# A change to a kernel

A Trainium2 kernel in raw Bass. Each change is traced through the code before it is run; then its result is given, and at the end why.

## The kernel

This version passes the check below. Parts that the changes do not touch are left out, as marked.

~~~python
from contextlib import ExitStack
import concourse.bass as bass
from concourse import mybir
F32 = mybir.dt.float32
F32R = mybir.dt.float32r
ALU = mybir.AluOpType
ACT = mybir.ActivationFunctionType
AX = mybir.AxisListType
def metaformer_kernel(nc, x, w_d, w_u, w_r, w_l, router_w, router_b, expert_w, expert_b, out):
    B, C, H, W = x.shape
    TAPS = w_d.shape[-1]
    E = expert_w.shape[0]
    P = 2 * C
    HP, WP = H // 2, W // 2
    SH = TAPS // 2 + 1
    SHIFTS = [0, -1, 1, -2, 2]
    TAPE = TAPS + 1
    G = 2
    BG = B // G
    REG = B * W
    NV, NH = BG * WP, HP * BG
    CH = 4
    BC = B // CH
    NC = REG // CH
    TN = 128
    TILES = -(-REG // TN)
    TAIL = REG - (TILES - 1) * TN
    NG = TILES * 2
    BIG = 1.0e30
    ctx = ExitStack()
    with ctx:
        def sb(name, shape, dt=F32):
            return ctx.enter_context(nc.sbuf_tensor(name, shape, dt))
        def sem(name):
            return ctx.enter_context(nc.semaphore(name))
# ... lines 36 to 39 left out
        parts = sb("parts", [P, 2 * 2 * REG], F32R)
        nwv = SH * P
        vw = parts[:, 0:4 * nwv].rearrange("p (k l s m) -> p k l s m", k=2, l=2, s=SH)
        NPAD = BG * (WP + 2)
        carry = parts[:, 4 * nwv:4 * nwv + 2 * G * NPAD].rearrange("p (l g b w) -> p l g b w", l=2, g=G, b=BG)
        tok = parts[:, :].rearrange("p (s l n) -> p s l n", s=2, l=2)
        NSM = NG * E
        scratch = sb("scratch", [P, 2 * E * P + 9 * NSM])
# ... lines 48 to 50 left out
        gated = scratch[:, 0:2 * E * P].rearrange("p (a e m) -> p a e m", a=2, e=E)
        sm = scratch[:, 2 * E * P:].rearrange("p (k n e) -> p k n e", k=9, e=E)
        logit, hit, first, rest, second, gate1, gate2 = (sm[:, k] for k in range(7))
        gate = [sm[:, 7], sm[:, 8]]
        late = sb("late", [P, REG])
        hw = late[:, 0:2 * nwv].rearrange("p (k s m) -> p k s m", k=2, s=SH)
        logit_c = late[0:2 * E, :]
        kbuf = sb("kbuf", [P, G, HP, BG])
        sq = sb("sq", [P, 2, NC])
        lnv = sb("lnv", [P, 2, NC])
        rstd = sb("rstd", [P, 2, NC])
        xn = sb("xn", [P, 1, NC])
        ident = sb("ident", [P, P])
        mean_w = sb("mean_w", [P, P])
        center_w = sb("center_w", [P, P])
        eps_c = sb("eps_c", [P, 2])
        rank_w = sb("rank_w", [P, NG, E])
        ew = sb("ew", [P, E * C + E])
        eb = sb("eb", [P, E * C + E])
        em = sb("em", [P, 2, E * C], F32R)
        rm_f = sb("rm_f", [P, P])
        rm = sb("rm", [P, 2, P], F32R)
        best = sb("best", [P, 6, NG])
        banks = [ctx.enter_context(nc.psum_tensor(f"bank{i}", [P, 512], F32)) for i in range(8)]
        CONV = [0, 1]
        CEN, VAR = [2, 3], [4, 5]
        OUTS = [[0, 1], [2, 3]]
        TCEN, AUX = 4, 5
        SUM = [6, 7]
        s_wraw = sem("s_wraw")
        s_eraw = sem("s_eraw")
        s_x = [sem("s_x0"), sem("s_x1")]
# ... lines 83 to 91 left out
        s_em = sem("s_em")
# ... lines 93 to 107 left out
        s_t = sem("s_t")
        s_d2 = sem("s_d2")
        s_sq2 = sem("s_sq2")
        s_v2 = sem("s_v2")
        s_ln2 = sem("s_ln2")
        s_r2 = sem("s_r2")
        s_xn2 = sem("s_xn2")
        s_th = sem("s_th")
        s_tl = sem("s_tl")
        s_lg = sem("s_lg")
        s_lc = sem("s_lc")
        s_lt = sem("s_lt")
        s_sm = sem("s_sm")
        s_ex = sem("s_ex")
        s_p = sem("s_p")
        s_g = sem("s_g")
        s_ps = sem("s_ps")
        s_y = sem("s_y")
        s_o = sem("s_o")
        s_out = sem("s_out")
        block = ctx.enter_context(nc.Block())
        def pair_view(dram, j, q):
            return dram.rearrange("b c (j q) w -> q j c b w", q=2)[q, j]
        @block.sync
        def _(sp):
            def load(j, slot):
                for q in range(2):
                    sp.dma_start(x_in[q * C:(q + 1) * C, slot], pair_view(x, j, q)).then_inc(s_x[slot], 16)
            load(0, 0)
            load(1, 1)
            with sp.Fori(1, HP // 2) as i:
                for slot in range(2):
                    sp.wait_ge(s_d, 2 * CH * i - CH + CH * slot)
                    load(2 * i + slot, slot)
            for slot in range(2):
                sp.wait_ge(s_d, CH * (HP - 1 + slot))
                load(slot, slot)
            def store(j):
                sp.wait_ge(s_o, 2 + TILES * (j + 1))
                for q in range(2):
                    sp.dma_start(pair_view(out, j, q), cols[q * C:(q + 1) * C, j]).then_inc(s_out, 16)
            with sp.Fori(0, HP // 2 - 1) as i:
                for slot in range(2):
                    sp.wait_ge(s_t, CH * (2 * i + slot + 1))
                    load(2 * i + slot + 2, slot)
                    store(2 * i + slot)
            store(HP - 2)
            store(HP - 1)
            sp.wait_ge(s_out, HP * 32)
        @block.gpsimd
        def _(pool):
            nc.gpsimd.memset(ident[:, :], 0.0).then_inc(s_id0, 1)
            pool.wait_ge(s_id0, 1)
            nc.gpsimd.affine_select(out=ident[:, :], in_=ident[:, :], compare_op=ALU.not_equal, fill=1.0,
                                    base=0, pattern=[[-1, P]], channel_multiplier=1).then_inc(s_id, 1)
            def residual(j, slot, c):
                t = cols[:, j, c * BC:(c + 1) * BC]
                nc.gpsimd.tensor_tensor(t, t, x_in[:, slot, c * BC:(c + 1) * BC], ALU.add).then_inc(s_t, 1)
            def pair_sums(n, par):
                pool.wait_ge(s_g, 2 * n + 2 + 4)
                nc.gpsimd.tensor_tensor(gated[:, par, 0:4], gated[:, par, 0:4], gated[:, par, 4:8], ALU.add).then_inc(s_ps, 1)
                pool.wait_ge(s_ps, 2 * n + 1)
                nc.gpsimd.tensor_tensor(gated[:, par, 0:2], gated[:, par, 0:2], gated[:, par, 2:4], ALU.add).then_inc(s_ps, 1)
            def region(j, slot, tiles, tokens, nj, nslot, visit):
                for p in range(TILES):
                    if tokens and p in (0, 1, 3, 5):
                        if p == 0:
                            pool.wait_ge(s_x[nslot], 32 * (HP // 2 + visit))
                        residual(nj, nslot, (p + 1) // 2)
                    if tiles:
                        pair_sums(TILES * j + p, (TILES * slot + p) % 2)
            for g in range(G):
                pool.wait_ge(s_cb[g], 2 * W - 2)
            region(None, None, False, True, 0, 0, 1)
            region(0, 0, True, True, 1, 1, 1)
            with pool.Fori(1, HP // 2) as i:
                region(2 * i - 1, 1, True, True, 2 * i, 0, i + 1)
                region(2 * i, 0, True, True, 2 * i + 1, 1, i + 1)
            region(HP - 1, 1, True, False, None, None, None)
        SMN = 19
        NCST = 4 + E + 2 + 1
        @block.scalar
        def _(act):
# ... lines 191 to 270 left out
            def copy_back(u, w):
                for g in range(G):
                    act.wait_ge(s_k[g], u + 1)
                    act.activation(cols[:, :, g * BG:(g + 1) * BG, w], kbuf[:, g], ACT.Copy).then_inc(s_cb[g], 1)
# ... lines 275 to 279 left out
            def norm_square(j, c):
                act.wait_ge(s_d2, CH * j + c + 1)
                act.activation(sq[:, 0], banks[TCEN][:, 0:NC], ACT.Square).then_inc(s_sq2, 1)
            def norm_std(j, c):
                n = CH * j + c
                act.wait_ge(s_v2, n + 1)
                act.wait_ge(s_xn2, n)
                act.activation(lnv[:, 0], banks[AUX][:, 0:NC], ACT.Ln, bias=eps_c[:, 1:2]).then_inc(s_ln2, 1)
                act.wait_ge(s_ln2, n + 1)
                act.activation(rstd[:, 0], lnv[:, 0], ACT.Exp, scale=-0.5).then_inc(s_r2, 1)
            def round_tokens(j, slot, c):
                act.wait_ge(s_xn2, CH * j + c + 1)
                act.activation(tok[:, slot, 0, c * NC:(c + 1) * NC], xn[:, 0], ACT.Identity,
                               bias=1.0).then_inc(s_th, 1)
            def take_logits(j, c):
                act.wait_ge(s_lg, CH * j + c + 1)
                act.activation(logit_c[:, c * NC:(c + 1) * NC], banks[AUX][0:2 * E, 0:NC], ACT.Copy).then_inc(s_lc, 1)
            def exponential(j):
                act.wait_ge(s_sm, SMN * j + 12)
                act.activation(best[:, 3], best[:, 2], ACT.Exp).then_inc(s_ex, 1)
            def tokens(j, slot, reused):
                for c in range(CH):
                    if c == 0:
                        norm_square(j, 0)
                        norm_std(j, 0)
                        if reused:
                            act.wait_ge(s_p, 2 * TILES * (j - 1))
                    round_tokens(j, slot, c)
                    if c < CH - 1:
                        norm_square(j, c + 1)
                    take_logits(j, c)
                    if c < CH - 1:
                        norm_std(j, c + 1)
                exponential(j)
            tokens(0, 0, False)
            tokens(1, 1, False)
            with act.Fori(1, HP // 2) as i:
                for slot in range(2):
                    tokens(2 * i + slot, slot, True)
        @block.vector
        def _(dve):
            nc.vector.memset(best[:, :, :], 0.0).then_inc(s_xn, 2)
            nc.vector.memset(tape, 0.0).then_inc(s_tape0, 1)
            nc.vector.memset(parts[:, 4 * nwv:4 * nwv + 2 * G * NPAD].bitcast(F32), 0.0).then_inc(s_tape0, 1)
            nc.vector.memset(rm_f[:, :], 0.0).then_inc(s_g, 4)
            nc.vector.memset(lnv[:, 0, 0:1], 0.0).then_inc(s_o, 2)
            nc.vector.memset(lnv[:, 0, 1:2], 0.0).then_inc(s_tra, 1)
            for g in range(G):
                nc.vector.memset(lnv[:, 1, g:g + 1], 0.0).then_inc(s_cb[g], 1)
            for q in range(2):
                for a in range(2):
# ... lines 331 to 363 left out
            dve.wait_ge(s_eraw, 6 * 16)
            nc.vector.tensor_tensor(ew[:, 0:E * C], ew[:, 0:E * C], banks[0][:, 0:E * C], ALU.subtract).then_inc(s_em, 1)
            nc.vector.tensor_tensor(ew[:, E * C:], ew[:, E * C:], banks[1][:, 0:E], ALU.subtract).then_inc(s_em, 1)
            dve.wait_ge(s_em, 2)
            nc.vector.scalar_tensor_tensor(ew[:, :], eb[:, :], 1.0 / C, ew[:, :], ALU.mult, ALU.add).then_inc(s_em, 1)
            dve.wait_ge(s_em, 3)
            dve.wait_ge(s_g, 4)
            nc.vector.tensor_copy(em[:, 0], ew[:, 0:E * C]).then_inc(s_em, 1)
            for q in range(2):
                nc.vector.tensor_copy(rm_f[q * C:(q + 1) * C, q * E:(q + 1) * E], ew[q * C:(q + 1) * C, E * C:]).then_inc(s_em, 1)
            dve.wait_ge(s_em, 6)
            nc.vector.tensor_tensor(em[:, 1], ew[:, 0:E * C], em[:, 0].bitcast(F32), ALU.subtract).then_inc(s_em, 1)
            nc.vector.tensor_copy(rm[:, 0], rm_f[:, :]).then_inc(s_em, 1)
            dve.wait_ge(s_em, 8)
            nc.vector.tensor_tensor(rm[:, 1], rm_f[:, :], rm[:, 0].bitcast(F32), ALU.subtract).then_inc(s_em, 1)
            for g in range(G):
                dve.wait_ge(s_h[g], 1)
                nc.vector.tensor_tensor(carry[:, 1, g, :, 1:WP + 1], rows[:, 0, g * BG:(g + 1) * BG],
                                        carry[:, 0, g, :, 1:WP + 1].bitcast(F32),
                                        ALU.subtract).then_inc(s_l[g], 1)
            def down_step(t, g, between):
                row = rows[:, t, g * BG:(g + 1) * BG]
# ... lines 386 to 425 left out
            PM = 2 * G
# ... lines 427 to 467 left out
            def flat(j):
                return cols[:, j].rearrange("p b w -> p (b w)")
            def normalise(j, c):
                n = CH * j + c
                dve.wait_ge(s_r2, n + 1)
                if c > 0:
                    dve.wait_ge(s_tl, n)
                nc.vector.tensor_tensor(xn[:, 0], banks[TCEN][:, 0:NC], rstd[:, 0], ALU.mult).then_inc(s_xn2, 1)
            def second_part(j, slot, c):
                dve.wait_ge(s_th, CH * j + c + 1)
                nc.vector.scalar_tensor_tensor(tok[:, slot, 1, c * NC:(c + 1) * NC], xn[:, 0], 1.0,
                                               tok[:, slot, 0, c * NC:(c + 1) * NC].bitcast(F32),
                                               ALU.add, ALU.subtract).then_inc(s_tl, 1)
            def spread(v):
                return v.unsqueeze(2).to_broadcast([P, NG, E])
            m1, m2, gap, ex, den, idx = (best[:, k] for k in range(6))
            def softmax_steps(j, slot):
                v = nc.vector
                return [
                    lambda: v.tensor_copy(logit, banks[AUX][:, 0:NSM].rearrange("p (n e) -> p n e", e=E)),
                    lambda: v.tensor_reduce(m1, logit, AX.X, ALU.max),
                    lambda: v.tensor_tensor(hit, logit, spread(m1), ALU.is_equal),
                    lambda: v.tensor_tensor(hit, hit, rank_w[:, :, :], ALU.mult),
                    lambda: v.tensor_reduce(idx, hit, AX.X, ALU.max),
                    lambda: v.tensor_tensor(first, rank_w[:, :, :], spread(idx), ALU.is_equal),
                    lambda: v.scalar_tensor_tensor(rest, first, -BIG, logit, ALU.mult, ALU.add),
                    lambda: v.tensor_reduce(m2, rest, AX.X, ALU.max),
                    lambda: v.tensor_tensor(hit, rest, spread(m2), ALU.is_equal),
                    lambda: v.tensor_tensor(hit, hit, rank_w[:, :, :], ALU.mult),
                    lambda: v.tensor_reduce(idx, hit, AX.X, ALU.max),
                    lambda: v.tensor_tensor(gap, m2, m1, ALU.subtract),
                    lambda: v.tensor_tensor(second, rank_w[:, :, :], spread(idx), ALU.is_equal),
                    lambda: v.tensor_scalar(den, ex, 1.0, None, ALU.add),
                    lambda: v.reciprocal(m1, den),
                    lambda: v.tensor_tensor(gate1, first, spread(m1), ALU.mult),
                    lambda: v.scalar_tensor_tensor(gate2, second, 1.0, spread(ex), ALU.mult, ALU.mult),
                    lambda: v.tensor_tensor(gate2, gate2, spread(m1), ALU.mult),
                    lambda: v.tensor_tensor(gate[slot], gate1, gate2, ALU.add),
                ]
            def softmax(j, slot, lo, hi):
                steps = softmax_steps(j, slot)
                for k in range(lo, hi):
                    if k == 0:
                        dve.wait_ge(s_lt, j + 1)
                    elif k == 13:
                        dve.wait_ge(s_ex, j + 1)
                    if k > 0:
                        dve.wait_ge(s_sm, SMN * j + k)
                    steps[k]().then_inc(s_sm, 1)
            def gate_tile(j, slot, p, before):
                n, par = TILES * j + p, (TILES * slot + p) % 2
                if p == 0:
                    dve.wait_ge(s_sm, SMN * (j + 1))
                if p >= 2 or before:
                    dve.wait_ge(s_y, n - 1)
                for q in range(2):
                    dve.wait_ge(s_p, 2 * n + q + 1)
                    src = banks[OUTS[par][q]][:, 0:E * C].rearrange("p (e c) -> p e c", e=E)
                    scl = gate[slot][:, 2 * p + q].unsqueeze(2).to_broadcast([P, E, C])
                    nc.vector.tensor_tensor(gated[:, par, :, q * C:(q + 1) * C], src, scl, ALU.mult).then_inc(s_g, 1)
            def add_out(j, slot, p):
                n, par = TILES * j + p, (TILES * slot + p) % 2
                width, off = (TN, 0) if p < TILES - 1 else (TAIL, TN - TAIL)
                dst = flat(j)[:, p * TN:p * TN + width]
                dve.wait_ge(s_y, n + 1)
                nc.vector.tensor_tensor(dst, banks[SUM[par]][:, off:off + width], dst, ALU.add).then_inc(s_o, 1)
            def add_behind(j, slot, p, before):
                if p >= 2:
                    add_out(j, slot, p - 2)
                elif before:
                    add_out(j - 1, 1 - slot, TILES + p - 2)
            def region(j, slot, tiles, tokens, nj, nslot, before):
                for p in range(TILES):
                    if tokens and p in (2, 4, 6, 8):
                        normalise(nj, p // 2 - 1)
                    if tiles:
                        gate_tile(j, slot, p, before)
                        add_behind(j, slot, p, before)
                    if tokens:
                        if p in (2, 4, 6, 8):
                            second_part(nj, nslot, p // 2 - 1)
                        if p >= TILES - 3:
                            k = p - (TILES - 3)
                            softmax(nj, nslot, (0, 6, 13)[k], (6, 13, SMN)[k])
            region(None, None, False, True, 0, 0, False)
            region(0, 0, True, True, 1, 1, False)
            with dve.Fori(1, HP // 2) as i:
                region(2 * i - 1, 1, True, True, 2 * i, 0, True)
                region(2 * i, 0, True, True, 2 * i + 1, 1, True)
            region(HP - 1, 1, True, False, None, None, True)
# ... lines 558 to 560 left out
        def _(pe):
# ... lines 562 to 642 left out
            def center_tokens(j, c):
                n = CH * j + c
                pe.wait_ge(s_t, n + 1)
                pe.wait_ge(s_xn2, n)
                mm(banks[TCEN][:, 0:NC], center_w[:, :],
                   cols[:, j, c * BC:(c + 1) * BC].rearrange("p b w -> p (b w)"),
                   start=True, stop=True).then_inc(s_d2, 1)
            def variance_tokens(j, c, first):
                n = CH * j + c
                pe.wait_ge(s_sq2, n + 1)
                if c > 0:
                    pe.wait_ge(s_lc, n)
                elif not first:
                    pe.wait_ge(s_sm, SMN * (j - 1) + 1)
                mm(banks[AUX][:, 0:NC], mean_w[:, :], sq[:, 0], start=True, stop=True).then_inc(s_v2, 1)
            def logits(j, slot, c):
                n = CH * j + c
                pe.wait_ge(s_tl, n + 1)
                span = slice(c * NC, (c + 1) * NC)
                mm(banks[AUX][:, 0:NC], rm[:, 0], tok[:, slot, 0, span], start=True, stop=False)
                mm(banks[AUX][:, 0:NC], rm[:, 1], tok[:, slot, 0, span], start=False, stop=False)
                mm(banks[AUX][:, 0:NC], rm[:, 0], tok[:, slot, 1, span], start=False, stop=True).then_inc(s_lg, 1)
            def tile_lo(p):
                return min(p * TN, REG - TN)
            def turn_logits(j):
                pe.wait_ge(s_lc, CH * (j + 1))
                for p in range(TILES):
                    last = mm(banks[AUX][:, 2 * E * p:2 * E * (p + 1)], logit_c[:, tile_lo(p):tile_lo(p) + TN],
                              ident[0:2 * E, 0:2 * E], start=True, stop=True)
                last.then_inc(s_lt, 1)
            def experts(j, slot, p):
                n, par = TILES * j + p, (TILES * slot + p) % 2
                span = slice(tile_lo(p), tile_lo(p) + TN)
                pe.wait_ge(s_g, 2 * n + 2)
                for a, b in ((0, 0), (0, 1), (1, 0)):
                    for q in range(2):
                        half = slice(q * C, (q + 1) * C)
                        last = mm(banks[OUTS[par][q]][:, 0:E * C], tok[half, slot, a, span], em[half, b],
                                  start=(a, b) == (0, 0), stop=(a, b) == (1, 0))
                        if (a, b) == (1, 0):
                            last.then_inc(s_p, 1)
            def sum_experts(n, par):
                pe.wait_ge(s_ps, 2 * n + 2)
                pe.wait_ge(s_o, n + 1)
                for e in range(2):
                    last = mm(banks[SUM[par]][:, 0:TN], gated[:, par, e], ident[:, :],
                              start=e == 0, stop=e == 1, is_transpose=True)
                last.then_inc(s_y, 1)
            def region(j, slot, tiles, tokens, nj, nslot, before, first):
                for p in range(TILES):
                    if tokens and p in (3, 5, 7, 9):
                        logits(nj, nslot, p // 2 - 1)
                    if tiles:
                        experts(j, slot, p)
                        if p >= 2 or before:
                            sum_experts(TILES * j + p - 2, (TILES * slot + p) % 2)
                    if tokens:
                        if p in (0, 2, 4, 6):
                            center_tokens(nj, p // 2)
                        if p in (1, 3, 5, 7):
                            variance_tokens(nj, p // 2, first)
                        if p == 10:
                            turn_logits(nj)
            pe.wait_ge(s_em, 9)
            region(None, None, False, True, 0, 0, False, True)
            region(0, 0, True, True, 1, 1, False, False)
            with pe.Fori(1, HP // 2) as i:
                region(2 * i - 1, 1, True, True, 2 * i, 0, True, False)
                region(2 * i, 0, True, True, 2 * i + 1, 1, True, False)
            region(HP - 1, 1, True, False, None, None, True, False)
            sum_experts(TILES * HP - 2, 0)
            sum_experts(TILES * HP - 1, 1)
_INS = ['x', 'L0_conv_w_d', 'L0_conv_w_u', 'L0_conv_w_r', 'L0_conv_w_l',
        'L0_ffn_router_w', 'L0_ffn_router_b', 'L0_ffn_expert_w', 'L0_ffn_expert_b']
def kernel(**inputs):
    import numpy as np
    import concourse.bacc as bacc
    from concourse.bass_utils import run_bass_kernel_spmd
    nc = bacc.Bacc("TRN2", target_bir_lowering=False, num_devices=1)
    arrays, args = {}, []
    for name in _INS:
        a = np.ascontiguousarray(inputs[name])
        arrays[name] = a
        args.append(nc.dram_tensor(name, a.shape, mybir.dt.from_np(a.dtype), kind="ExternalInput").ap())
    shape = arrays['x'].shape
    args.append(nc.dram_tensor("result", shape, F32, kind="ExternalOutput").ap())
    metaformer_kernel(nc, *args)
    r = run_bass_kernel_spmd(nc, [arrays], core_ids=[0])
    return r.results[0]["result"]
~~~

## The check

Each version is built for the chip and then run in the instruction-level simulator with its race detector on. The run must end, and the outputs must be finite and agree with the reference within bounds. A version can fail by a data race, a semaphore race, a deadlock, NaN or inf, wrong values, a read of memory that it has not written, or a refusal by the build. The simulator fills memory that was never written with NaN and refuses most reads of bytes that still belong to an earlier tile. The race detector takes semaphore waits and drains, with what follows from them, as order. Queue order serves between TensorE's matmuls and transposes, except in the row-tile case below; on another engine it does not order a compute instruction's write after an earlier compute instruction's read, whatever the distance. It also counts as data races, when nothing orders them, two engines on one PSUM bank and 32-partition quadrant, reads included; two matmuls from different row tiles of one tiling mode into one bank and quadrant; and two Pool instructions in which different Q7 cores both read or both write the same 16 partitions, the cores being counted from each operand's start partition. A wait on an engine's compute instruction covers its earlier compute instructions. Most reads of SBUF or PSUM bytes last written under another tensor's name are refused, padding included.

## Change 1, to the kernel above

~~~diff
--- before.py
+++ after.py
@@ -42,19 +42,19 @@
         vw = parts[:, 0:4 * nwv].rearrange("p (k l s m) -> p k l s m", k=2, l=2, s=SH)
         NPAD = BG * (WP + 2)
         carry = parts[:, 4 * nwv:4 * nwv + 2 * G * NPAD].rearrange("p (l g b w) -> p l g b w", l=2, g=G, b=BG)
-        tok = parts[:, :].rearrange("p (s l n) -> p s l n", s=2, l=2)
+        tok = parts[:, :].rearrange("p (s q n) -> p s q n", s=2, q=2)
         NSM = NG * E
         scratch = sb("scratch", [P, 2 * E * P + 9 * NSM])
         raw_w = scratch[:, 0:4 * C * TAPS].rearrange("p (k n) -> p k n", k=4)
         tape = act_buf[:, (HP * REG - 4 * C * TAPE):].rearrange("p (k t c) -> p k t c", k=4, t=TAPE)
         new_row = scratch[:, 0:2 * 2 * G * NV].rearrange("p (a q g n) -> p a q g n", a=2, q=2, g=G)
-        gated = scratch[:, 0:2 * E * P].rearrange("p (a e m) -> p a e m", a=2, e=E)
         sm = scratch[:, 2 * E * P:].rearrange("p (k n e) -> p k n e", k=9, e=E)
         logit, hit, first, rest, second, gate1, gate2 = (sm[:, k] for k in range(7))
         gate = [sm[:, 7], sm[:, 8]]
-        late = sb("late", [P, REG])
+        late = sb("late", [P, SH * 2 * P])
         hw = late[:, 0:2 * nwv].rearrange("p (k s m) -> p k s m", k=2, s=SH)
-        logit_c = late[0:2 * E, :]
+        gated = [scratch[:, 0:E * P], scratch[:, E * P:2 * E * P], late[:, 0:E * P]]
+        gated = [g.rearrange("p (e m) -> p e m", e=E) for g in gated]
         kbuf = sb("kbuf", [P, G, HP, BG])
         sq = sb("sq", [P, 2, NC])
         lnv = sb("lnv", [P, 2, NC])
@@ -68,15 +68,27 @@
         ew = sb("ew", [P, E * C + E])
         eb = sb("eb", [P, E * C + E])
         em = sb("em", [P, 2, E * C], F32R)
-        rm_f = sb("rm_f", [P, P])
-        rm = sb("rm", [P, 2, P], F32R)
+        rm = sb("rm", [P, 2, E], F32R)
         best = sb("best", [P, 6, NG])
         banks = [ctx.enter_context(nc.psum_tensor(f"bank{i}", [P, 512], F32)) for i in range(8)]
         CONV = [0, 1]
         CEN, VAR = [2, 3], [4, 5]
         OUTS = [[0, 1], [2, 3]]
-        TCEN, AUX = 4, 5
+        TLN = [4, 5]
+        LOG = TLN[0]
         SUM = [6, 7]
+        ACT_TILES = (0, 2, 4, 6, 7, 8, 9, 11)
+        SEQ = 2 * TILES
+        def gates(engine, j, p, q):
+            mine = [(a, b) for a in range(TILES) for b in range(2) if (a in ACT_TILES and b == 1) == (engine == "act")]
+            return len(mine) * j + sum(m <= (p, q) for m in mine)
+        def stage(slot, p):
+            return gated[(TILES * slot + p) % 3]
+        def stage_age(slot, p):
+            k = TILES * slot + p
+            return next(d for d in range(1, SEQ) if (k - d) % SEQ % 3 == k % 3)
+        def later(n):
+            return not isinstance(n, int) or n > 0
         s_wraw = sem("s_wraw")
         s_eraw = sem("s_eraw")
         s_x = [sem("s_x0"), sem("s_x1")]
@@ -114,13 +126,12 @@
         s_xn2 = sem("s_xn2")
         s_th = sem("s_th")
         s_tl = sem("s_tl")
-        s_lg = sem("s_lg")
-        s_lc = sem("s_lc")
         s_lt = sem("s_lt")
         s_sm = sem("s_sm")
         s_ex = sem("s_ex")
         s_p = sem("s_p")
         s_g = sem("s_g")
+        s_ga = sem("s_ga")
         s_ps = sem("s_ps")
         s_y = sem("s_y")
         s_o = sem("s_o")
@@ -146,13 +157,17 @@
                 sp.wait_ge(s_o, 2 + TILES * (j + 1))
                 for q in range(2):
                     sp.dma_start(pair_view(out, j, q), cols[q * C:(q + 1) * C, j]).then_inc(s_out, 16)
-            with sp.Fori(0, HP // 2 - 1) as i:
+            def reload(j, slot):
+                sp.wait_ge(s_t, CH * (j - 1))
+                load(j, slot)
+            reload(2, 0)
+            with sp.Fori(0, HP // 2 - 2) as i:
                 for slot in range(2):
-                    sp.wait_ge(s_t, CH * (2 * i + slot + 1))
-                    load(2 * i + slot + 2, slot)
+                    reload(2 * i + slot + 3, 1 - slot)
                     store(2 * i + slot)
-            store(HP - 2)
-            store(HP - 1)
+            reload(HP - 1, 1)
+            for j in range(HP - 4, HP):
+                store(j)
             sp.wait_ge(s_out, HP * 32)
         @block.gpsimd
         def _(pool):
@@ -163,28 +178,36 @@
             def residual(j, slot, c):
                 t = cols[:, j, c * BC:(c + 1) * BC]
                 nc.gpsimd.tensor_tensor(t, t, x_in[:, slot, c * BC:(c + 1) * BC], ALU.add).then_inc(s_t, 1)
-            def pair_sums(n, par):
-                pool.wait_ge(s_g, 2 * n + 2 + 4)
-                nc.gpsimd.tensor_tensor(gated[:, par, 0:4], gated[:, par, 0:4], gated[:, par, 4:8], ALU.add).then_inc(s_ps, 1)
-                pool.wait_ge(s_ps, 2 * n + 1)
-                nc.gpsimd.tensor_tensor(gated[:, par, 0:2], gated[:, par, 0:2], gated[:, par, 2:4], ALU.add).then_inc(s_ps, 1)
-            def region(j, slot, tiles, tokens, nj, nslot, visit):
+            def pair_sums(j, slot, p):
+                pool.wait_ge(s_g, gates("dve", j, p, 1))
+                if p in ACT_TILES:
+                    pool.wait_ge(s_ga, gates("act", j, p, 1))
+                buf = stage(slot, p)
+                nc.gpsimd.tensor_tensor(buf[:, 0:4], buf[:, 0:4], buf[:, 4:8], ALU.add).then_inc(s_ps, 1)
+            def region(j, slot, ahead, visit):
                 for p in range(TILES):
-                    if tokens and p in (0, 1, 3, 5):
-                        if p == 0:
-                            pool.wait_ge(s_x[nslot], 32 * (HP // 2 + visit))
-                        residual(nj, nslot, (p + 1) // 2)
-                    if tiles:
-                        pair_sums(TILES * j + p, (TILES * slot + p) % 2)
+                    if ahead is not None and p in (6, 8, 10, 12):
+                        if p == 6:
+                            pool.wait_ge(s_x[slot], 32 * (HP // 2 + visit))
+                        residual(ahead, slot, p // 2 - 3)
+                    if j is not None:
+                        pair_sums(j, slot, p)
             for g in range(G):
                 pool.wait_ge(s_cb[g], 2 * W - 2)
-            region(None, None, False, True, 0, 0, 1)
-            region(0, 0, True, True, 1, 1, 1)
-            with pool.Fori(1, HP // 2) as i:
-                region(2 * i - 1, 1, True, True, 2 * i, 0, i + 1)
-                region(2 * i, 0, True, True, 2 * i + 1, 1, i + 1)
-            region(HP - 1, 1, True, False, None, None, None)
+            region(None, 0, 0, 1)
+            region(None, 1, 1, 1)
+            region(0, 0, 2, 2)
+            with pool.Fori(1, HP // 2 - 1) as i:
+                region(2 * i - 1, 1, 2 * i + 1, i + 1)
+                region(2 * i, 0, 2 * i + 2, i + 2)
+            region(HP - 3, 1, HP - 1, HP // 2)
+            region(HP - 2, 0, None, None)
+            region(HP - 1, 1, None, None)
         SMN = 19
+        GAP_STEP = 12
+        STEP_AT = [(7, 1), (7, 2), (8, 0), (8, 1), (8, 2), (9, 0), (9, 1), (9, 2), (10, 0), (10, 1), (10, 2),
+                   (10, 2), (11, 0), (11, 1), (11, 1), (11, 2), (11, 2), (12, 0), (12, 1)]
+        EXP_TILE = STEP_AT[GAP_STEP - 1][0] + 1
         NCST = 4 + E + 2 + 1
         @block.scalar
         def _(act):
@@ -279,49 +302,69 @@
                 copy_back(u, w)
             def norm_square(j, c):
                 act.wait_ge(s_d2, CH * j + c + 1)
-                act.activation(sq[:, 0], banks[TCEN][:, 0:NC], ACT.Square).then_inc(s_sq2, 1)
+                act.activation(sq[:, c % 2], banks[TLN[c % 2]][:, 0:NC], ACT.Square).then_inc(s_sq2, 1)
             def norm_std(j, c):
                 n = CH * j + c
                 act.wait_ge(s_v2, n + 1)
-                act.wait_ge(s_xn2, n)
-                act.activation(lnv[:, 0], banks[AUX][:, 0:NC], ACT.Ln, bias=eps_c[:, 1:2]).then_inc(s_ln2, 1)
+                act.activation(lnv[:, c % 2], banks[TLN[1 - c % 2]][:, 0:NC], ACT.Ln, bias=eps_c[:, 1:2]).then_inc(s_ln2, 1)
                 act.wait_ge(s_ln2, n + 1)
-                act.activation(rstd[:, 0], lnv[:, 0], ACT.Exp, scale=-0.5).then_inc(s_r2, 1)
-            def round_tokens(j, slot, c):
+                act.activation(rstd[:, c % 2], lnv[:, c % 2], ACT.Exp, scale=-0.5).then_inc(s_r2, 1)
+            def first_part(j, slot, c):
                 act.wait_ge(s_xn2, CH * j + c + 1)
-                act.activation(tok[:, slot, 0, c * NC:(c + 1) * NC], xn[:, 0], ACT.Identity,
-                               bias=1.0).then_inc(s_th, 1)
-            def take_logits(j, c):
-                act.wait_ge(s_lg, CH * j + c + 1)
-                act.activation(logit_c[:, c * NC:(c + 1) * NC], banks[AUX][0:2 * E, 0:NC], ACT.Copy).then_inc(s_lc, 1)
+                if c == 0 and later(j - 1):
+                    act.wait_ge(s_p, 2 * TILES * (j - 1))
+                for q in range(2):
+                    half = slice(q * C, (q + 1) * C)
+                    act.activation(tok[half, slot, q, c * NC:(c + 1) * NC], xn[half, 0], ACT.Identity,
+                                   bias=1.0).then_inc(s_th, 1)
             def exponential(j):
-                act.wait_ge(s_sm, SMN * j + 12)
+                act.wait_ge(s_sm, SMN * j + GAP_STEP)
                 act.activation(best[:, 3], best[:, 2], ACT.Exp).then_inc(s_ex, 1)
-            def tokens(j, slot, reused):
-                for c in range(CH):
-                    if c == 0:
-                        norm_square(j, 0)
-                        norm_std(j, 0)
-                        if reused:
-                            act.wait_ge(s_p, 2 * TILES * (j - 1))
-                    round_tokens(j, slot, c)
-                    if c < CH - 1:
-                        norm_square(j, c + 1)
-                    take_logits(j, c)
-                    if c < CH - 1:
-                        norm_std(j, c + 1)
-                exponential(j)
-            tokens(0, 0, False)
-            tokens(1, 1, False)
-            with act.Fori(1, HP // 2) as i:
-                for slot in range(2):
-                    tokens(2 * i + slot, slot, True)
+            def gate_odd(j, slot, p):
+                n = TILES * j + p
+                act.wait_ge(s_sm, SMN * (j + 1))
+                if later(n - stage_age(slot, p) + 1):
+                    act.wait_ge(s_y, n - stage_age(slot, p) + 1)
+                act.wait_ge(s_p, 2 * n + 2)
+                for e in range(E):
+                    last = act.activation(stage(slot, p)[:, e, C:P], banks[OUTS[(TILES * slot + p) % 2][1]][:, e * C:(e + 1) * C],
+                                          ACT.Copy, scale=gate[slot][:, 2 * p + 1, e:e + 1])
+                last.then_inc(s_ga, 1)
+            def region(j, slot, now, ahead):
+                for p in range(TILES):
+                    if now is not None:
+                        if p in (1, 3, 5):
+                            first_part(now, 1 - slot, (p + 1) // 2)
+                        if p in (1, 3):
+                            norm_square(now, (p + 3) // 2)
+                        if p in (0, 2, 4):
+                            norm_std(now, p // 2 + 1)
+                        if p == EXP_TILE:
+                            exponential(now)
+                    if ahead is not None:
+                        if p == 10:
+                            norm_square(ahead, 0)
+                        if p == 11:
+                            norm_std(ahead, 0)
+                        if p == 12:
+                            first_part(ahead, slot, 0)
+                            norm_square(ahead, 1)
+                    if j is not None and p in ACT_TILES:
+                        gate_odd(j, slot, p)
+            region(None, 0, None, 0)
+            region(None, 1, 0, 1)
+            region(0, 0, 1, 2)
+            with act.Fori(1, HP // 2 - 1) as i:
+                region(2 * i - 1, 1, 2 * i, 2 * i + 1)
+                region(2 * i, 0, 2 * i + 1, 2 * i + 2)
+            region(HP - 3, 1, HP - 2, HP - 1)
+            region(HP - 2, 0, HP - 1, None)
+            region(HP - 1, 1, None, None)
         @block.vector
         def _(dve):
             nc.vector.memset(best[:, :, :], 0.0).then_inc(s_xn, 2)
             nc.vector.memset(tape, 0.0).then_inc(s_tape0, 1)
             nc.vector.memset(parts[:, 4 * nwv:4 * nwv + 2 * G * NPAD].bitcast(F32), 0.0).then_inc(s_tape0, 1)
-            nc.vector.memset(rm_f[:, :], 0.0).then_inc(s_g, 4)
             nc.vector.memset(lnv[:, 0, 0:1], 0.0).then_inc(s_o, 2)
             nc.vector.memset(lnv[:, 0, 1:2], 0.0).then_inc(s_tra, 1)
             for g in range(G):
@@ -367,15 +410,11 @@
             dve.wait_ge(s_em, 2)
             nc.vector.scalar_tensor_tensor(ew[:, :], eb[:, :], 1.0 / C, ew[:, :], ALU.mult, ALU.add).then_inc(s_em, 1)
             dve.wait_ge(s_em, 3)
-            dve.wait_ge(s_g, 4)
             nc.vector.tensor_copy(em[:, 0], ew[:, 0:E * C]).then_inc(s_em, 1)
-            for q in range(2):
-                nc.vector.tensor_copy(rm_f[q * C:(q + 1) * C, q * E:(q + 1) * E], ew[q * C:(q + 1) * C, E * C:]).then_inc(s_em, 1)
-            dve.wait_ge(s_em, 6)
+            nc.vector.tensor_copy(rm[:, 0], ew[:, E * C:]).then_inc(s_em, 1)
+            dve.wait_ge(s_em, 5)
             nc.vector.tensor_tensor(em[:, 1], ew[:, 0:E * C], em[:, 0].bitcast(F32), ALU.subtract).then_inc(s_em, 1)
-            nc.vector.tensor_copy(rm[:, 0], rm_f[:, :]).then_inc(s_em, 1)
-            dve.wait_ge(s_em, 8)
-            nc.vector.tensor_tensor(rm[:, 1], rm_f[:, :], rm[:, 0].bitcast(F32), ALU.subtract).then_inc(s_em, 1)
+            nc.vector.tensor_tensor(rm[:, 1], ew[:, E * C:], rm[:, 0].bitcast(F32), ALU.subtract).then_inc(s_em, 1)
             for g in range(G):
                 dve.wait_ge(s_h[g], 1)
                 nc.vector.tensor_tensor(carry[:, 1, g, :, 1:WP + 1], rows[:, 0, g * BG:(g + 1) * BG],
@@ -470,21 +509,24 @@
             def normalise(j, c):
                 n = CH * j + c
                 dve.wait_ge(s_r2, n + 1)
-                if c > 0:
-                    dve.wait_ge(s_tl, n)
-                nc.vector.tensor_tensor(xn[:, 0], banks[TCEN][:, 0:NC], rstd[:, 0], ALU.mult).then_inc(s_xn2, 1)
+                if later(n):
+                    dve.wait_ge(s_tl, 2 * n)
+                nc.vector.tensor_tensor(xn[:, 0], banks[TLN[c % 2]][:, 0:NC], rstd[:, c % 2], ALU.mult).then_inc(s_xn2, 1)
             def second_part(j, slot, c):
-                dve.wait_ge(s_th, CH * j + c + 1)
-                nc.vector.scalar_tensor_tensor(tok[:, slot, 1, c * NC:(c + 1) * NC], xn[:, 0], 1.0,
-                                               tok[:, slot, 0, c * NC:(c + 1) * NC].bitcast(F32),
-                                               ALU.add, ALU.subtract).then_inc(s_tl, 1)
+                dve.wait_ge(s_th, 2 * (CH * j + c + 1))
+                span = slice(c * NC, (c + 1) * NC)
+                for q in range(2):
+                    half, other = slice(q * C, (q + 1) * C), slice((1 - q) * C, (2 - q) * C)
+                    nc.vector.scalar_tensor_tensor(tok[other, slot, q, span], xn[half, 0], 1.0,
+                                                   tok[half, slot, q, span].bitcast(F32),
+                                                   ALU.add, ALU.subtract).then_inc(s_tl, 1)
             def spread(v):
                 return v.unsqueeze(2).to_broadcast([P, NG, E])
             m1, m2, gap, ex, den, idx = (best[:, k] for k in range(6))
             def softmax_steps(j, slot):
                 v = nc.vector
                 return [
-                    lambda: v.tensor_copy(logit, banks[AUX][:, 0:NSM].rearrange("p (n e) -> p n e", e=E)),
+                    lambda: v.tensor_reduce(logit, banks[LOG][:, 0:2 * NSM].rearrange("p (n l e) -> p n e l", l=2, e=E), AX.X, ALU.add),
                     lambda: v.tensor_reduce(m1, logit, AX.X, ALU.max),
                     lambda: v.tensor_tensor(hit, logit, spread(m1), ALU.is_equal),
                     lambda: v.tensor_tensor(hit, hit, rank_w[:, :, :], ALU.mult),
@@ -499,62 +541,71 @@
                     lambda: v.tensor_tensor(second, rank_w[:, :, :], spread(idx), ALU.is_equal),
                     lambda: v.tensor_scalar(den, ex, 1.0, None, ALU.add),
                     lambda: v.reciprocal(m1, den),
+                    lambda: v.tensor_tensor(m2, ex, m1, ALU.mult),
                     lambda: v.tensor_tensor(gate1, first, spread(m1), ALU.mult),
-                    lambda: v.scalar_tensor_tensor(gate2, second, 1.0, spread(ex), ALU.mult, ALU.mult),
-                    lambda: v.tensor_tensor(gate2, gate2, spread(m1), ALU.mult),
+                    lambda: v.tensor_tensor(gate2, second, spread(m2), ALU.mult),
                     lambda: v.tensor_tensor(gate[slot], gate1, gate2, ALU.add),
                 ]
-            def softmax(j, slot, lo, hi):
+            def softmax(j, slot, at):
                 steps = softmax_steps(j, slot)
-                for k in range(lo, hi):
-                    if k == 0:
-                        dve.wait_ge(s_lt, j + 1)
-                    elif k == 13:
-                        dve.wait_ge(s_ex, j + 1)
-                    if k > 0:
-                        dve.wait_ge(s_sm, SMN * j + k)
-                    steps[k]().then_inc(s_sm, 1)
-            def gate_tile(j, slot, p, before):
-                n, par = TILES * j + p, (TILES * slot + p) % 2
-                if p == 0:
-                    dve.wait_ge(s_sm, SMN * (j + 1))
-                if p >= 2 or before:
-                    dve.wait_ge(s_y, n - 1)
-                for q in range(2):
-                    dve.wait_ge(s_p, 2 * n + q + 1)
-                    src = banks[OUTS[par][q]][:, 0:E * C].rearrange("p (e c) -> p e c", e=E)
-                    scl = gate[slot][:, 2 * p + q].unsqueeze(2).to_broadcast([P, E, C])
-                    nc.vector.tensor_tensor(gated[:, par, :, q * C:(q + 1) * C], src, scl, ALU.mult).then_inc(s_g, 1)
+                for k in range(SMN):
+                    if STEP_AT[k] == at:
+                        if k == 0:
+                            dve.wait_ge(s_lt, j + 1)
+                        elif k == GAP_STEP + 1:
+                            dve.wait_ge(s_ex, j + 1)
+                        if k > 0:
+                            dve.wait_ge(s_sm, SMN * j + k)
+                        steps[k]().then_inc(s_sm, 1)
+            def gate_half(j, slot, p, q):
+                n = TILES * j + p
+                if q == 0:
+                    if p == 0:
+                        dve.wait_ge(s_sm, SMN * (j + 1))
+                    if later(n - stage_age(slot, p) + 1):
+                        dve.wait_ge(s_y, n - stage_age(slot, p) + 1)
+                dve.wait_ge(s_p, 2 * n + q + 1)
+                src = banks[OUTS[(TILES * slot + p) % 2][q]][:, 0:E * C].rearrange("p (e c) -> p e c", e=E)
+                scl = gate[slot][:, 2 * p + q].unsqueeze(2).to_broadcast([P, E, C])
+                nc.vector.tensor_tensor(stage(slot, p)[:, :, q * C:(q + 1) * C], src, scl, ALU.mult).then_inc(s_g, 1)
             def add_out(j, slot, p):
                 n, par = TILES * j + p, (TILES * slot + p) % 2
                 width, off = (TN, 0) if p < TILES - 1 else (TAIL, TN - TAIL)
                 dst = flat(j)[:, p * TN:p * TN + width]
                 dve.wait_ge(s_y, n + 1)
                 nc.vector.tensor_tensor(dst, banks[SUM[par]][:, off:off + width], dst, ALU.add).then_inc(s_o, 1)
-            def add_behind(j, slot, p, before):
+            def add_behind(j, slot, p):
                 if p >= 2:
                     add_out(j, slot, p - 2)
-                elif before:
+                elif later(j):
                     add_out(j - 1, 1 - slot, TILES + p - 2)
-            def region(j, slot, tiles, tokens, nj, nslot, before):
+            def region(j, slot, now, ahead):
                 for p in range(TILES):
-                    if tokens and p in (2, 4, 6, 8):
-                        normalise(nj, p // 2 - 1)
-                    if tiles:
-                        gate_tile(j, slot, p, before)
-                        add_behind(j, slot, p, before)
-                    if tokens:
-                        if p in (2, 4, 6, 8):
-                            second_part(nj, nslot, p // 2 - 1)
-                        if p >= TILES - 3:
-                            k = p - (TILES - 3)
-                            softmax(nj, nslot, (0, 6, 13)[k], (6, 13, SMN)[k])
-            region(None, None, False, True, 0, 0, False)
-            region(0, 0, True, True, 1, 1, False)
-            with dve.Fori(1, HP // 2) as i:
-                region(2 * i - 1, 1, True, True, 2 * i, 0, True)
-                region(2 * i, 0, True, True, 2 * i + 1, 1, True)
-            region(HP - 1, 1, True, False, None, None, True)
+                    if now is not None and p in (1, 3, 5):
+                        normalise(now, (p + 1) // 2)
+                    if ahead is not None and p == TILES - 1:
+                        normalise(ahead, 0)
+                    for part in range(3):
+                        if j is not None:
+                            if part == 2:
+                                add_behind(j, slot, p)
+                            elif part == 0 or p not in ACT_TILES:
+                                gate_half(j, slot, p, part)
+                        if now is not None:
+                            softmax(now, 1 - slot, (p, part))
+                    if now is not None and p in (1, 3, 5):
+                        second_part(now, 1 - slot, (p + 1) // 2)
+                    if ahead is not None and p == TILES - 1:
+                        second_part(ahead, slot, 0)
+            region(None, 0, None, 0)
+            region(None, 1, 0, 1)
+            region(0, 0, 1, 2)
+            with dve.Fori(1, HP // 2 - 1) as i:
+                region(2 * i - 1, 1, 2 * i, 2 * i + 1)
+                region(2 * i, 0, 2 * i + 1, 2 * i + 2)
+            region(HP - 3, 1, HP - 2, HP - 1)
+            region(HP - 2, 0, HP - 1, None)
+            region(HP - 1, 1, None, None)
             add_out(HP - 1, 1, TILES - 2)
             add_out(HP - 1, 1, TILES - 1)
         @block.tensor
@@ -643,75 +694,91 @@
             def center_tokens(j, c):
                 n = CH * j + c
                 pe.wait_ge(s_t, n + 1)
-                pe.wait_ge(s_xn2, n)
-                mm(banks[TCEN][:, 0:NC], center_w[:, :],
+                if c > 0:
+                    pe.wait_ge(s_ln2, n)
+                elif later(j):
+                    pe.wait_ge(s_sm, SMN * (j - 1) + 1)
+                mm(banks[TLN[c % 2]][:, 0:NC], center_w[:, :],
                    cols[:, j, c * BC:(c + 1) * BC].rearrange("p b w -> p (b w)"),
                    start=True, stop=True).then_inc(s_d2, 1)
-            def variance_tokens(j, c, first):
+            def variance_tokens(j, c):
                 n = CH * j + c
                 pe.wait_ge(s_sq2, n + 1)
-                if c > 0:
-                    pe.wait_ge(s_lc, n)
-                elif not first:
-                    pe.wait_ge(s_sm, SMN * (j - 1) + 1)
-                mm(banks[AUX][:, 0:NC], mean_w[:, :], sq[:, 0], start=True, stop=True).then_inc(s_v2, 1)
-            def logits(j, slot, c):
-                n = CH * j + c
-                pe.wait_ge(s_tl, n + 1)
-                span = slice(c * NC, (c + 1) * NC)
-                mm(banks[AUX][:, 0:NC], rm[:, 0], tok[:, slot, 0, span], start=True, stop=False)
-                mm(banks[AUX][:, 0:NC], rm[:, 1], tok[:, slot, 0, span], start=False, stop=False)
-                mm(banks[AUX][:, 0:NC], rm[:, 0], tok[:, slot, 1, span], start=False, stop=True).then_inc(s_lg, 1)
+                if later(n):
+                    pe.wait_ge(s_xn2, n)
+                mm(banks[TLN[1 - c % 2]][:, 0:NC], mean_w[:, :], sq[:, c % 2], start=True, stop=True).then_inc(s_v2, 1)
             def tile_lo(p):
                 return min(p * TN, REG - TN)
-            def turn_logits(j):
-                pe.wait_ge(s_lc, CH * (j + 1))
+            def logits(j, slot, c):
+                pe.wait_ge(s_tl, 2 * (CH * j + c + 1))
+                if c == 0:
+                    pe.wait_ge(s_ln2, CH * (j + 1))
                 for p in range(TILES):
-                    last = mm(banks[AUX][:, 2 * E * p:2 * E * (p + 1)], logit_c[:, tile_lo(p):tile_lo(p) + TN],
-                              ident[0:2 * E, 0:2 * E], start=True, stop=True)
-                last.then_inc(s_lt, 1)
+                    if c * NC < tile_lo(p) + TN <= (c + 1) * NC:
+                        for q in range(2):
+                            k = 2 * E * (2 * p + q)
+                            last = mm(banks[LOG][:, k:k + 2 * E], tok[:, slot, q, tile_lo(p):tile_lo(p) + TN],
+                                      rm[:, :, :].rearrange("p l e -> p (l e)"), start=True, stop=True)
+                if c == CH - 1:
+                    last.then_inc(s_lt, 1)
             def experts(j, slot, p):
-                n, par = TILES * j + p, (TILES * slot + p) % 2
-                span = slice(tile_lo(p), tile_lo(p) + TN)
-                pe.wait_ge(s_g, 2 * n + 2)
-                for a, b in ((0, 0), (0, 1), (1, 0)):
-                    for q in range(2):
-                        half = slice(q * C, (q + 1) * C)
-                        last = mm(banks[OUTS[par][q]][:, 0:E * C], tok[half, slot, a, span], em[half, b],
-                                  start=(a, b) == (0, 0), stop=(a, b) == (1, 0))
-                        if (a, b) == (1, 0):
-                            last.then_inc(s_p, 1)
-            def sum_experts(n, par):
-                pe.wait_ge(s_ps, 2 * n + 2)
+                n, span = TILES * j + p, slice(tile_lo(p), tile_lo(p) + TN)
+                for q in range(2):
+                    sem_g, engine = (s_ga, "act") if q == 1 and (p - 2) % TILES in ACT_TILES else (s_g, "dve")
+                    if p >= 2:
+                        pe.wait_ge(sem_g, gates(engine, j, p - 2, q))
+                    elif later(j):
+                        pe.wait_ge(sem_g, gates(engine, j - 1, p - 2 + TILES, q))
+                    for b in range(2):
+                        last = mm(banks[OUTS[(TILES * slot + p) % 2][q]][:, 0:E * C], tok[:, slot, q, span], em[:, b],
+                                  start=b == 0, stop=b == 1)
+                    last.then_inc(s_p, 1)
+            def sum_experts(j, slot, p):
+                n = TILES * j + p
+                pe.wait_ge(s_ps, n + 1)
                 pe.wait_ge(s_o, n + 1)
-                for e in range(2):
-                    last = mm(banks[SUM[par]][:, 0:TN], gated[:, par, e], ident[:, :],
-                              start=e == 0, stop=e == 1, is_transpose=True)
+                for e in range(E // 2):
+                    last = mm(banks[SUM[(TILES * slot + p) % 2]][:, 0:TN], stage(slot, p)[:, e], ident[:, :],
+                              start=e == 0, stop=e == E // 2 - 1, is_transpose=True)
                 last.then_inc(s_y, 1)
-            def region(j, slot, tiles, tokens, nj, nslot, before, first):
+            def region(j, slot, now, ahead):
                 for p in range(TILES):
-                    if tokens and p in (3, 5, 7, 9):
-                        logits(nj, nslot, p // 2 - 1)
-                    if tiles:
+                    if now is not None and p == 7:
+                        logits(now, 1 - slot, CH - 1)
+                    if j is not None:
                         experts(j, slot, p)
-                        if p >= 2 or before:
-                            sum_experts(TILES * j + p - 2, (TILES * slot + p) % 2)
-                    if tokens:
-                        if p in (0, 2, 4, 6):
-                            center_tokens(nj, p // 2)
-                        if p in (1, 3, 5, 7):
-                            variance_tokens(nj, p // 2, first)
+                    if now is not None:
+                        if p in (5, 6):
+                            for c in ((0, 1), (2,))[p - 5]:
+                                logits(now, 1 - slot, c)
+                        if p in (0, 2, 4):
+                            variance_tokens(now, p // 2 + 1)
+                        if p in (1, 3):
+                            center_tokens(now, (p + 3) // 2)
+                    if ahead is not None:
                         if p == 10:
-                            turn_logits(nj)
-            pe.wait_ge(s_em, 9)
-            region(None, None, False, True, 0, 0, False, True)
-            region(0, 0, True, True, 1, 1, False, False)
-            with pe.Fori(1, HP // 2) as i:
-                region(2 * i - 1, 1, True, True, 2 * i, 0, True, False)
-                region(2 * i, 0, True, True, 2 * i + 1, 1, True, False)
-            region(HP - 1, 1, True, False, None, None, True, False)
-            sum_experts(TILES * HP - 2, 0)
-            sum_experts(TILES * HP - 1, 1)
+                            center_tokens(ahead, 0)
+                        if p == 11:
+                            variance_tokens(ahead, 0)
+                        if p == 12:
+                            center_tokens(ahead, 1)
+                    if j is not None:
+                        if p >= 2:
+                            sum_experts(j, slot, p - 2)
+                        elif later(j):
+                            sum_experts(j - 1, 1 - slot, TILES + p - 2)
+            pe.wait_ge(s_em, 7)
+            region(None, 0, None, 0)
+            region(None, 1, 0, 1)
+            region(0, 0, 1, 2)
+            with pe.Fori(1, HP // 2 - 1) as i:
+                region(2 * i - 1, 1, 2 * i, 2 * i + 1)
+                region(2 * i, 0, 2 * i + 1, 2 * i + 2)
+            region(HP - 3, 1, HP - 2, HP - 1)
+            region(HP - 2, 0, HP - 1, None)
+            region(HP - 1, 1, None, None)
+            sum_experts(HP - 1, 1, TILES - 2)
+            sum_experts(HP - 1, 1, TILES - 1)
 _INS = ['x', 'L0_conv_w_d', 'L0_conv_w_u', 'L0_conv_w_r', 'L0_conv_w_l',
         'L0_ffn_router_w', 'L0_ffn_router_b', 'L0_ffn_expert_w', 'L0_ffn_expert_b']
 def kernel(**inputs):
~~~

### Trace

1. Diff inventory.
- `tok` is re-indexed by token half `q`. `late` becomes SH*2*P floats. `gated` becomes three buffers, the third in `late`. `logit_c` and `rm_f` go, and `rm` is [P,2,E].
- Banks: `TLN=[4,5]`, `LOG`=4. New: `ACT_TILES`, `gates`, `stage`, `stage_age`, `later`. `s_lg`/`s_lc` go and `s_ga` arrives.
- SP: `reload` runs further ahead. Pool: one halving add per tile, residuals at p=6,8,10,12.
- ACT: two-buffer normalisation, `first_part`, `gate_odd`. DVE: `s_g` seed removed, `rm` built from `ew`, `second_part` crosses halves, softmax spread by `STEP_AT`.
- PE: banks alternate, logits are made token-major, experts contract K=128, four transposes per sum.

2. Shapes. Schedule positions reach p=12 and the old turning step sits at p=10, so TILES=13 fits. REG/4 must fit a bank; REG=1568, NC=392, TAIL=32 serve as trial numbers. E=8, C=64. Five `SHIFTS` suggest SH=5, so `late` has 1280 floats: `hw` needs 2*640=1280 and the third stage needs 1024. NSM=208, so LOG needs 416 of 512 columns. `late` does not grow beyond this scale and the rm buffers shrink.

3. Arithmetic. Is the full-K product right? `tok[half,slot,q]` holds the rounded part and `tok[other,slot,q]` the remainder. `ew` already serves both halves (old `em[half, b]`), so `em[:, b]` gives (hi+lo)*em_b, and b=0,1 sum to the whole. Logits: 16 columns (l,e) per n=2p+q, summed over l by `"p n e l"` with `AX.X`. Tile ends 128..384, 512..768, 896..1152, 1280..1568 fall to c=0,1,2,3, so each tile is made once after its last chunk. Each has `start=True` and no accumulation is open beside it in bank 4.

4. Operands. `second_part` has both inputs start at `half`; only the output starts in the other half, so the differing-quadrant hazard of two SBUF inputs does not arise. `gate_odd` uses a [P,1] scale, which the Trainium skill's ScalarE page allows as a pointer operand. Pool touches SBUF only. The fp32 transposes accumulated two before and now four; the PSUM page's "never accumulates" concerns 1- and 2-byte elements.

5. Setup counts. `s_em`: 2, 3, then em0=4, rm0=5, em1=6, rm1=7. DVE waits 5 and PE waits 7. `s_g` now starts at 0 and `gates` counts from 0: 13+5=18 DVE halves and 8 ACT halves per region.

6. Banks 4/5. Center c writes TLN[c%2]; its predecessor there, variance c-1, was read by Ln, and `pe.wait_ge(s_ln2, n)` closes it. Variance c writes the bank of center c-1: Square c-1 is covered by `s_sq2`, normalise c-1 by `pe.wait_ge(s_xn2, n)`. Logits in bank 4 follow variance 3 there, closed by `s_ln2 >= CH*(j+1)`. Center(ahead,0) at p=10 waits `SMN*(j-1)+1`, the step that reads LOG.

7. Same-engine reuse. `lnv[c%2]`: could Ln c+2 overwrite what Exp c still reads? v2 for c+2 needs xn2 of c+1, which needed r2 of c+1, so Exp c is complete. `rstd` closes by the same chain. `sq[c%2]`: center c+2 follows variance c on PE and `s_d2` covers it. `xn`: `s_tl >= 2n` covers DVE, and through `s_th` ACT.

8. Tok reuse. `first_part(ahead, slot, 0)` in region j passes ahead=j+2, so it waits s_p >= 26(j+1), all experts of j. `second_part` follows `s_th`, so the low halves inherit that. For j=0,1 the chain through `s_t` and the `s_cb` wait precedes. The conv readers behind it are partly left out; their closing `copy_back` waits are unchanged.

9. Stage ring. A 26-tile cycle modulo 3 is not seamless: k=0 has age 2 (24%3=0), k=1 has age 2 (25%3=1), k=2 has age 5 (23), others 3. Does the formula know? `stage_age` scans `(k - d) % SEQ % 3` and returns exactly these. Tile n waits s_y >= n-age+1, the sum of tile n-age. At j=0 the first three tiles get non-positive values and no wait, being first uses; k=3 waits 1. Both writers wait, DVE in q=0 and ACT in `gate_odd`.
   `late` is written as `late` and its third stage is filled in both column halves before Pool reads it.

10. Expert banks. Experts p waits the two gates of p-2. p=0: (p-2)%13=11 is in ACT_TILES, giving act count 8j, which is `gates("act", j-1, 11, 1)`. p=1: tile 12, DVE count 18j. Middle p=7: tile 5 is DVE. DVE and ACT read different banks of a pair. Pool waits both counts for an ACT tile. Sum n waits `s_ps` n+1 and `s_o` n+1, where seed 2 makes the latter add_out n-2, freeing the SUM bank.

11. Softmax. The list has 19 lambdas and `STEP_AT` 19 entries. Gap is index 11, at (10,2), so EXP_TILE=11 and s_sm >= 19j+12. Den, index 13 at (11,1), waits `s_ex`. m2 is rewritten only after gap. `gate[1-slot]` is rewritten at (12,1); its readers in region j-1 are finished, since add_out of tile (j-1,12) at p=1 waited `s_y`, which follows `s_ps` and both gate counts.

12. Deadlock at the tight spot. PE p=10: center(ahead,0), sum 8. DVE (10,2): add_out 8, then steps 10 and 11. ACT p=11: exponential, then norm_std fed by PE's variance at p=11, which needs only Square at ACT p=10. DVE p=12: normalise(ahead,0). PE p=12: experts 12 needs gates of tile 10, done; center(ahead,1) needs ln2. ACT `first_part` needs experts 12 and xn2. No edge returns. Next region, p=0: variance(now,1) uses Square from ACT p=12, then sum n-2 releases the age-2 gate. Logits 3 at PE p=7 needs second_part at DVE p=5.

13. SP and Pool. `reload(j)` waits s_t 4(j-1), the residuals through j-2, last readers of that slot. Loop i=0 loads 3 to slot 1 and 4 to slot 0; the last trip loads HP-2, then HP-1 and four stores. Visits: j=2 waits 32*(HP/2+2), j=2i+1 visit i+1, j=HP-1 visit HP/2. Load j+2 sits behind store(j-2), which completes early in region j-1, so it is not circular.

14. Forecast. Nothing failed. The riskiest new access is the stage write at the cycle wrap, closed by `wait_ge(s_y, n - stage_age(slot, p) + 1)`; next is logits into bank 4, closed by `s_ln2 >= CH*(j+1)`. Residual doubt lies with left-out conv lines and builder treatment of ACT.Copy with a pointer scale. The version is expected to pass.

Verdict before the run: it passes the check (chance of passing: 80 in 100).

### Result

The version passed the check.

## Why change 1 passed

A near version failed with a data race:

~~~text
PsumBankConflict: PSUM bank conflict (core 0): PE WRITE(bank6) and the earlier DVE READ(bank6) both use PSUM bank 6, partitions 0-31, and nothing orders them: the earlier instruction is DVE instruction #1121 and engine PE is only synchronized with DVE instructions through #1119.
Prior Instruction I-2908 : DVE TensorTensor wait:S[s_y]>=1 out=[dt.float32@act_buf_set:[[28800, 128], [1, 128]]] in=[dt.float32@bank6_set:[[512, 128], [1, 128]], dt.float32@act_buf_set:[[28800, 128], [1, 128]]] op=AluOpType.add  update:S[s_o]++1
[cut]
~~~

From that version to this one (the hunks that bear on the fault; 3 others are left out):

~~~diff
--- before.py
+++ after.py
@@ -75,7 +75,7 @@
         CEN, VAR = [2, 3], [4, 5]
         OUTS = [[0, 1], [2, 3]]
-        TLN = [4, 7]
-        LOG = 5
-        SUM = [banks[6][:, 0:TN], banks[6][:, 256:256 + TN]]
+        TLN = [4, 5]
+        LOG = TLN[0]
+        SUM = [6, 7]
         ACT_TILES = (0, 2, 4, 6, 7, 8, 9, 11)
         SEQ = 2 * TILES
@@ -574,5 +574,5 @@
                 dst = flat(j)[:, p * TN:p * TN + width]
                 dve.wait_ge(s_y, n + 1)
-                nc.vector.tensor_tensor(dst, SUM[par][:, off:off + width], dst, ALU.add).then_inc(s_o, 1)
+                nc.vector.tensor_tensor(dst, banks[SUM[par]][:, off:off + width], dst, ALU.add).then_inc(s_o, 1)
             def add_behind(j, slot, p):
                 if p >= 2:
@@ -737,5 +739,5 @@
                 pe.wait_ge(s_o, n + 1)
                 for e in range(E // 2):
-                    last = mm(SUM[(TILES * slot + p) % 2], stage(slot, p)[:, e], ident[:, :],
+                    last = mm(banks[SUM[(TILES * slot + p) % 2]][:, 0:TN], stage(slot, p)[:, e], ident[:, :],
                               start=e == 0, stop=e == E // 2 - 1, is_transpose=True)
                 last.then_inc(s_y, 1)
~~~

SUM reuse is the delicate place. `s_o` starts at 2, so `pe.wait_ge(s_o, n + 1)` proves only that the add_outs through tile n-2 have finished; the add_out of tile n-1 may still be reading. `SUM = [6, 7]` makes that safe. TILES is 13 and slot follows the parity of j, so `(TILES * slot + p) % 2` equals the parity of n. Sum n therefore writes the bank last read by add_out n-2, while add_out n-1 reads the other.

The near version gave both parities columns of bank 6, at 0 and at 256, under the same wait. Its message shows a DVE add with `S[s_y]>=1`, which is add_out 0, reading bank6 against a PE write to bank6. The PE instruction is not printed; it is likely a transpose of sum 1, whose `s_o` wait of 2 the seed alone meets. Disjoint columns do not help: the deciding rule, in the message and the Trainium skill's PSUM page, goes by bank and 32-partition quadrant. The indexing `banks[SUM[par]]` in `add_out` and its twin in `sum_experts` carry the separation.

On a chip. No chip run of this version is shown, and a pass in the simulator leaves that open.

The trace in hindsight. The forecast was right. Step 10 decided it: it counted the seed of 2, reached add_out n-2 and tied it to the SUM bank. Step 12 is false in one place: variance(ahead,0) "needs only Square at ACT p=10". It also waits `pe.wait_ge(s_xn2, n)` with n = CH*ahead, met by normalise(now,3) at DVE p=5, so no cycle follows. Step 2 rested on inferred shapes and trial numbers, and step 8 partly on left-out conv readers. The trial REG=1568 does not fit the message: `act_buf` has rows of 28800, the `tape` slice makes that HP*REG, and 13 tiles then give HP=18, REG=1600, NC=400 and TAIL=64. The last tile of step 3 ends at 1600, and the assignment of tiles to chunks stays the same. The pass settles in the simulator the closing doubts about those lines and about ACT.Copy with a pointer scale. Step 14 ranked the stage wrap riskiest; the near run broke at SUM.

To carry over. When two PSUM accumulators alternate under a semaphore seeded to lag by two tiles, check that they lie in different banks; disjoint columns of one bank leave the previous tile's reader unordered against the next write.
